# A change to a kernel

A Trainium2 kernel in raw Bass. Each change is traced through the code before it is run; then its result is given, and at the end why.

## The inputs

From the reference program:

~~~python
kernel_name = 'mk_rec_standalone_d1_rec_cafcfc'
_drawn_inputs = setup_inputs
def setup_inputs(seed: int = 0):
    np.random.seed(seed)
    _w = jnp.asarray
    def _rec_inputs():
        import jax
        import jax.numpy as jnp
        _rk = jax.random.key(seed)
        r_cin_inputs = 7.22013e-05 + 1.00017 * jax.random.normal(jax.random.fold_in(_rk, 1), (1024, 32, 64), jnp.float32)
        return r_cin_inputs
    r_cin_inputs = _rec_inputs()
    def _L0_rec_setup():
        import jax, jax.numpy as jnp
        import numpy as np
        FIELD = 32
        DIM = 64
        LAYER_SIZE = (128, 128)
        def _cin(x, weights, biases):
            B, F, D = x.shape
            hidden = x
            finals = []
            n_layers = len(weights)
            for i, (w, b) in enumerate(zip(weights, biases)):
                size = w.shape[0]
                z = jnp.einsum('bhd,bfd->bhfd', hidden, x).reshape(B, hidden.shape[1] * F, D)
                y = jnp.einsum('bcd,oc->bod', z, w) + b[None, :, None]
                y = jax.nn.relu(y)
                if i != n_layers - 1:
                    hidden, direct = (y[:, :size // 2, :], y[:, size // 2:, :])
                else:
                    direct = y
                finals.append(direct)
            return jnp.concatenate(finals, axis=1).sum(-1)
        key = jax.random.key(seed)
        ks = jax.random.split(key, 5)
        B = 4096
        x = jax.random.normal(ks[0], (B, FIELD, DIM), dtype=jnp.float32)
        field_nums = [FIELD]
        params = {}
        for i, size in enumerate(LAYER_SIZE):
            in_ch = field_nums[-1] * field_nums[0]
            fan = 1.0 / np.sqrt(in_ch)
            params[f'w{i}'] = jax.random.uniform(ks[1 + 2 * i % 4], (size, in_ch), minval=-fan, maxval=fan, dtype=jnp.float32)
            params[f'b{i}'] = jax.random.uniform(ks[2 + 2 * i % 4], (size,), minval=-fan, maxval=fan, dtype=jnp.float32)
            field_nums.append(size // 2)
        return {'cin_inputs': x, 'w0': params['w0'], 'b0': params['b0'], 'w1': params['w1'], 'b1': params['b1']}
    _L0_rec_all = _L0_rec_setup()
    _L0_rec_in = {k: v for k, v in _L0_rec_all.items() if k in ('w0', 'b0', 'w1', 'b1', )}
    del _L0_rec_all
    return {
        "r_cin_inputs": r_cin_inputs,
        "L0_rec_w0": _L0_rec_in["w0"],
        "L0_rec_b0": _L0_rec_in["b0"],
        "L0_rec_w1": _L0_rec_in["w1"],
        "L0_rec_b1": _L0_rec_in["b1"],
    }
def setup_inputs(seed=0):
    import zlib
    import numpy as np
    out = dict(_drawn_inputs(seed))
    spreads = {}
    factors = {}
    for name, (base, spread) in spreads.items():
        noise = np.random.default_rng([zlib.crc32(name.encode()), seed]).standard_normal(out[name].shape)
        drawn = base * np.exp(spread * noise) if base else spread * noise
        out[name] = jnp.asarray(drawn.astype(out[name].dtype))
    for name, factor in factors.items():
        out[name] = (out[name] * factor).astype(out[name].dtype)
    return out
~~~

## The kernel

This version passes the check below.

~~~python
from contextlib import ExitStack
import concourse.bass as bass
from concourse import mybir
ALU = mybir.AluOpType
ACT = mybir.ActivationFunctionType
F32 = mybir.dt.float32
F32R = mybir.dt.float32r
AX_X = mybir.AxisListType.X
P = 128
QUAD = 32
BATCH, FIELD, DIM = 1024, 32, 64
SIZE = 128
HID = SIZE // 2
COLS = BATCH * DIM
BANK = 512
C = 2 * BANK
NCHUNK = COLS // C
BPC = C // DIM
CQ = C // 4
T1 = 4
T2 = HID * FIELD // P
NROT = 8
XROWS = NROT - 1 + 3 * 8 + FIELD
RING = 5
ORDER = "22212212212212222222"
KIND_OF = "PVNPNVPNVPNNPVPNVPNN"
STEPS = [(int(a), ORDER[:n].count(a)) for n, a in enumerate(ORDER)]
STEPS1 = [s for s in STEPS if s[0] == 1]
STEPS2 = [s for s in STEPS if s[0] == 2]
KINDS = dict(zip(STEPS, KIND_OF))
POOL, DVE, NATIVE, SPLIT, ANY = "P", "V", "N", "PV", "PVN"
SWAP = T2 // 2
TILE2 = [k if k < SWAP else (k + 1) % NROT for k in range(T2)]
TILE1 = [k + 1 for k in range(T1)]
assert len(STEPS1) == T1 and len(STEPS2) == T2 and SWAP == NROT
RELU2_AFTER, SWAP_AFTER, SQ_AFTER, RELU1_AFTER = 3, 0, 4, 14
RED1_AFTER, RED2_AFTER = 2, 5
SQ_BEFORE_L1 = 3
SUB_LAG = 2
POOL_BEHIND = 0
assert STEPS.index((2, SWAP - 1)) <= RELU1_AFTER
LOW_LAG = 1
class Round:
    def __init__(self, r, parity, prev=None, layer1=True, layer2=True):
        self.r, self.parity, self.prev = r, parity, prev
        self.layer1, self.layer2 = layer1, layer2
        self.steps = STEPS if layer1 and layer2 else STEPS1 if layer1 else STEPS2
    def count(self, n, kinds=ANY):
        here = sum(KINDS[s] in kinds for s in self.steps[:n])
        if not self.layer2:
            return here
        return (sum(KINDS[s] in kinds for s in STEPS1)
                + sum(KINDS[s] in kinds for s in STEPS) * self.r + here)
    def slot(self, n):
        return (n if not self.layer2 else len(STEPS1) + n) % RING
    def back(self, n, k):
        if n >= k:
            return self, n - k
        if self.prev is None:
            return None
        return self.prev.back(len(self.prev.steps) + n, k)
assert len(STEPS) % RING == 0
def rounds(eng, one_round, between=None):
    first = Round(-1, 1, layer2=False)
    one_round(first)
    if between:
        between()
    second = Round(0, 0, first)
    one_round(second)
    one_round(Round(1, 1, second))
    with eng.Fori(1, NCHUNK // 2 - 1) as pair:
        even = Round(2 * pair, 0, Round(2 * pair - 1, 1))
        one_round(even)
        one_round(Round(2 * pair + 1, 1, even))
    before = Round(NCHUNK - 2, 0, Round(NCHUNK - 3, 1))
    one_round(before)
    last = Round(NCHUNK - 1, 1, before, layer1=False)
    one_round(last)
    return last
def wait(eng, sem, value):
    if isinstance(value, int) and value <= 0:
        return
    eng.wait_ge(sem, value)
def build(nc, x2, w1a, w1b, wsq, w2, bias, out_direct, out_top):
    with ExitStack() as ctx:
        def sb(name, shape, dt=F32):
            return ctx.enter_context(nc.sbuf_tensor(name, shape, dt))
        def ps(name, shape):
            return ctx.enter_context(nc.psum_tensor(name, shape, F32))
        def sem(name):
            return ctx.enter_context(nc.semaphore(name))
        x_row = sb("x_row", [P, C])
        x_rot = sb("x_rot", [P, 2, NROT, C])
        x_pack = sb("x_pack", [P, CQ])
        z, zh, zl = sb("z", [P, RING, C]), sb("zh", [P, RING, C], F32R), sb("zl", [P, RING, C], F32R)
        sq, sqh, sql = sb("sq", [P, CQ]), sb("sqh", [P, CQ], F32R), sb("sql", [P, CQ], F32R)
        direct = sb("direct", [P, C // 2])
        top = sb("top", [P, C])
        sum_direct = sb("sum_direct", [P, BATCH // 2])
        sum_top = sb("sum_top", [P, BATCH])
        w1h, w1l = sb("w1h", [P, T1, SIZE], F32R), sb("w1l", [P, T1, SIZE], F32R)
        w2h, w2l = sb("w2h", [P, T2, SIZE], F32R), sb("w2l", [P, T2, SIZE], F32R)
        wqh, wql = sb("wqh", [P, 4, SIZE], F32R), sb("wql", [P, 4, SIZE], F32R)
        natives = [k for layer, k in STEPS2 if KINDS[layer, k] == NATIVE]
        assert all(KINDS[s] != NATIVE for s in STEPS1)
        w2n = sb("w2n", [P, max(1, len(natives)), SIZE])
        biases = sb("biases", [P, 2])
        raw_w2 = x_rot[:, 1, 0:2, :].rearrange("p a (t o) -> p (a t) o", o=SIZE)
        raw_w1a = x_rot[:, 1, 2, 0:T1 * SIZE].rearrange("p (t o) -> p t o", o=SIZE)
        raw_w1b = x_rot[:, 1, 3, 0:T1 * SIZE].rearrange("p (t o) -> p t o", o=SIZE)
        raw_wsq = x_rot[:, 1, 4, 0:4 * SIZE].rearrange("p (g o) -> p g o", o=SIZE)
        folded_w1 = x_rot[:, 1, 5, 0:T1 * SIZE].rearrange("p (t o) -> p t o", o=SIZE)
        y1 = ps("y1", [P, C])
        y2 = ps("y2", [P, C])
        hidden = ps("hidden", [P, C])
        swapped = ps("swapped", [P, C])
        s_weights1 = sem("s_weights1")
        s_weights2 = sem("s_weights2")
        s_folded = sem("s_folded")
        s_w1high = sem("s_w1high")
        s_w1low = sem("s_w1low")
        s_w2high = sem("s_w2high")
        s_w2low = sem("s_w2low")
        s_row = sem("s_row")
        s_pack = sem("s_pack")
        s_rot = [[sem(f"s_rot{par}_{t}") for t in range(NROT)] for par in range(2)]
        s_prod = sem("s_prod")
        s_high = sem("s_high")
        s_low = {POOL: sem("s_low_pool"), DVE: sem("s_low_dve")}
        s_mmhigh = sem("s_mmhigh")
        s_mmlow = sem("s_mmlow")
        s_sq = sem("s_sq")
        s_sql = sem("s_sql")
        s_sqmm = sem("s_sqmm")
        s_hidden = sem("s_hidden")
        s_swapped = sem("s_swapped")
        s_direct = sem("s_direct")
        s_top = sem("s_top")
        s_red1 = sem("s_red1")
        s_red2 = sem("s_red2")
        s_out = sem("s_out")
        s_carry = sem("s_carry")
        W1_HIGH, W2_HIGH = 2, 1 + len(natives)
        def rows_of_x(n, quadrant_step, first=0, width=C):
            at = x2[bass.ds(n * XROWS + first, 1), :]
            return bass.AP(at.tensor, at.offset, [[quadrant_step, 4], [C, QUAD], [1, width]])
        def subtract(eng, R, n):
            who = KINDS[R.steps[n]]
            eng.wait_ge(s_high, R.count(n + 1, SPLIT))
            used = R.back(n, RING)
            if used:
                wait(eng, s_mmlow, used[0].count(used[1] + 1, SPLIT))
            eng.tensor_tensor(zl[:, R.slot(n), :], z[:, R.slot(n), :], zh[:, R.slot(n), :].bitcast(F32),
                              ALU.subtract).then_inc(s_low[who], 1)
        block = ctx.enter_context(nc.Block())
        @block.sync
        def _(sp):
            def load_row(n):
                sp.dma_start(x_row[:, :], rows_of_x(n, 4 * C)).then_inc(s_row, 16)
            def load_pack(n):
                sp.dma_start(x_pack[:, :], rows_of_x(n, CQ, width=CQ)).then_inc(s_pack, 16)
            def load_rot(n, par, t):
                sp.dma_start(x_rot[:, par, t, :], rows_of_x(n, 8 * C, first=t))\
                  .then_inc(s_rot[par][t], 16)
            def carry(sem, value):
                sp.wait_ge(sem, value)
                sp.sem_inc(s_carry, 1)
            load_row(0)
            load_rot(0, 0, 1)
            sp.dma_start(raw_w1a, w1a).then_inc(s_weights1, 16)
            sp.dma_start(raw_w1b, w1b).then_inc(s_weights1, 16)
            load_pack(0)
            sp.dma_start(raw_wsq, wsq).then_inc(s_weights1, 16)
            sp.dma_start(biases[:, :], bias).then_inc(s_weights1, 16)
            for t in range(2, T1 + 1):
                load_rot(0, 0, t)
            sp.dma_start(raw_w2, w2).then_inc(s_weights2, 16)
            for t in [0] + list(range(T1 + 1, NROT)):
                load_rot(0, 0, t)
            def one_round(R):
                for n, (layer, k) in enumerate(R.steps):
                    if layer == 2 and k >= SWAP and not is_late(R):
                        carry(s_prod, R.count(n + 1))
                        load_rot(R.r + 2, R.parity, TILE2[k])
                    if n == SQ_AFTER + 1 and R.layer1 and R.layer2 and not is_late(R):
                        carry(s_sq, 2 * (R.r + 2))
                        load_pack(R.r + 2)
                    if layer == 1 and k == T1 - 1 and not is_late(R):
                        carry(s_prod, R.count(n + 1))
                        load_row(R.r + 2)
            def is_late(R):
                return isinstance(R.r, int) and R.r + 2 >= NCHUNK
            def second_chunk():
                sp.wait_ge(s_w1low, 2)
                sp.wait_ge(s_w2high, W2_HIGH)
                sp.wait_ge(s_w2low, 1)
                for t in TILE1 + [t for t in range(NROT) if t not in TILE1]:
                    load_rot(1, 1, t)
                carry(s_sq, 2)
                load_pack(1)
            rounds(sp, one_round, second_chunk)
            sp.wait_ge(s_red1, NCHUNK)
            sp.dma_start(out_direct, sum_direct[:, :]).then_inc(s_out, 16)
            sp.wait_ge(s_red2, NCHUNK)
            sp.dma_start(out_top, sum_top[:, :]).then_inc(s_out, 16)
            sp.wait_ge(s_out, 32)
        @block.tensor
        def _(pe):
            def high_part(R, n):
                step = layer, k = R.steps[n]
                if k == 0 and layer == 1:
                    wait(pe, s_hidden, 2 * (R.r + 1))
                    wait(pe, s_swapped, 4 * (R.r + 1))
                    wait(pe, s_direct, 2 * (R.r + 1))
                if k == 0 and layer == 2:
                    wait(pe, s_top, R.r)
                if KINDS[step] == NATIVE:
                    pe.wait_ge(s_prod, R.count(n + 1))
                    y, last = (y2, k == T2 - 1)
                    for h in range(2):
                        mm = pe.matmul(y[:, h * BANK:(h + 1) * BANK], w2n[:, natives.index(k), :],
                                       z[:, R.slot(n), h * BANK:(h + 1) * BANK],
                                       start=k == 0, stop=last, skip_group_check=True)
                else:
                    y, wh, wl = (y1, w1h, w1l) if layer == 1 else (y2, w2h, w2l)
                    pe.wait_ge(s_high, R.count(n + 1, SPLIT))
                    for w in (wl, wh):
                        for h in range(2):
                            mm = pe.matmul(y[:, h * BANK:(h + 1) * BANK], w[:, k, :],
                                           zh[:, R.slot(n), h * BANK:(h + 1) * BANK],
                                           start=k == 0 and w is wl, stop=False, skip_group_check=True)
                mm.then_inc(s_mmhigh, 1)
            def low_part(R, n):
                step = layer, k = R.steps[n]
                y, wh = (y1, w1h) if layer == 1 else (y2, w2h)
                pe.wait_ge(s_low[KINDS[step]], R.count(n + 1, KINDS[step]))
                for h in range(2):
                    mm = pe.matmul(y[:, h * BANK:(h + 1) * BANK], wh[:, k, :],
                                   zl[:, R.slot(n), h * BANK:(h + 1) * BANK],
                                   start=False, stop=k == (T1 if layer == 1 else T2) - 1,
                                   skip_group_check=True)
                mm.then_inc(s_mmlow, 1)
            def squares(n):
                pe.wait_ge(s_sql, n + 1)
                for w, part in ((wql, sqh), (wqh, sqh), (wqh, sql)):
                    for g in range(4):
                        mm = pe.matmul(y1[:, g * CQ:(g + 1) * CQ], w[:, g, :], part[:, :],
                                       start=False, stop=False, skip_group_check=True)
                mm.then_inc(s_sqmm, 1)
            def one_round(R):
                for n, step in enumerate(R.steps):
                    if step == (1, SQ_BEFORE_L1):
                        squares(R.r + 1)
                    behind = R.back(n, LOW_LAG)
                    behind = behind and KINDS[behind[0].steps[behind[1]]] != NATIVE \
                        and (behind[0] is R or behind[0].layer2) and behind
                    if behind and KINDS[step] == NATIVE:
                        low_part(*behind)
                    high_part(R, n)
                    if behind and KINDS[step] != NATIVE:
                        low_part(*behind)
                if not R.layer2:
                    low_part(R, len(R.steps) - 1)
            def second_weights():
                pe.wait_ge(s_w2high, W2_HIGH)
                pe.wait_ge(s_w2low, 1)
            pe.wait_ge(s_w1high, W1_HIGH)
            pe.wait_ge(s_w1low, 2)
            rounds(pe, one_round, second_weights)
        @block.scalar
        def _(act):
            def relu_top(R):
                act.wait_ge(s_mmhigh, R.count(len(R.steps)))
                wait(act, s_red2, R.r)
                act.activation(top[:, :], y2[:, :], ACT.Relu, bias=biases[:, 1:2]).then_inc(s_top, 1)
            def relu_layer1(R):
                n = R.r + 1
                act.wait_ge(s_mmlow, R.count(R.steps.index((1, T1 - 1)) + 1, SPLIT))
                if R.layer2:
                    act.wait_ge(s_prod, R.count(R.steps.index((2, SWAP - 1)) + 1))
                for half in range(2):
                    act.activation(hidden[half * HID:(half + 1) * HID, :], y1[0:HID, :],
                                   ACT.Relu, bias=biases[0:HID, 0:1]).then_inc(s_hidden, 1)
                wait(act, s_red1, n)
                for half in range(2):
                    act.activation(direct[half * HID:(half + 1) * HID, :],
                                   y1[HID:P, half * BANK:(half + 1) * BANK],
                                   ACT.Relu, bias=biases[HID:P, 0:1]).then_inc(s_direct, 1)
            def relu_swapped(R):
                if R.prev.layer2:
                    act.wait_ge(s_prod, R.prev.count(len(R.prev.steps)))
                for q in range(4):
                    half = slice((q + 1) % 2 * QUAD, ((q + 1) % 2 + 1) * QUAD)
                    act.activation(swapped[q * QUAD:(q + 1) * QUAD, :], y1[half, :],
                                   ACT.Relu, bias=biases[half, 0:1]).then_inc(s_swapped, 1)
            def square(n):
                act.wait_ge(s_pack, 16 * (n + 1))
                wait(act, s_sqmm, n)
                act.activation(sq[:, :], x_pack[:, :], ACT.Square).then_inc(s_sq, 1)
                act.activation(sqh[:, :], x_pack[:, :], ACT.Square).then_inc(s_sq, 1)
            def one_round(R):
                for n, step in enumerate(R.steps):
                    if KINDS[step] != NATIVE:
                        act.wait_ge(s_prod, R.count(n + 1))
                        used = R.back(n, RING)
                        if used:
                            act.wait_ge(s_mmhigh, used[0].count(used[1] + 1))
                        act.activation(zh[:, R.slot(n), :], z[:, R.slot(n), :], ACT.Copy)\
                           .then_inc(s_high, 1)
                    if n == RELU2_AFTER and R.layer2 and R.prev.layer2:
                        relu_top(R.prev)
                    if n == SWAP_AFTER and R.layer2:
                        relu_swapped(R)
                    if n == SQ_AFTER and R.layer1 and R.layer2:
                        square(R.r + 1)
                    if n == RELU1_AFTER and R.layer1:
                        relu_layer1(R)
                if not R.layer2:
                    relu_layer1(R)
            act.wait_ge(s_weights1, 64)
            act.activation(wqh[:, :, :], raw_wsq, ACT.Copy).then_inc(s_w1high, 1)
            act.wait_ge(s_folded, 1)
            act.activation(w1h[:, :, :], folded_w1, ACT.Copy).then_inc(s_w1high, 1)
            square(0)
            def second_weights():
                act.wait_ge(s_weights2, 16)
                act.activation(w2h[:, :, :], raw_w2, ACT.Copy).then_inc(s_w2high, 1)
                for n, k in enumerate(natives):
                    act.activation(w2n[:, n, :], raw_w2[:, k, :], ACT.Copy).then_inc(s_w2high, 1)
            second_weights()
            relu_top(rounds(act, one_round))
        @block.gpsimd
        def _(pool):
            def low_square(n):
                pool.wait_ge(s_sq, 2 * (n + 1))
                pool.tensor_tensor(sql[:, :], sq[:, :], sqh[:, :].bitcast(F32),
                                   ALU.subtract).then_inc(s_sql, 1)
            def one_round(R):
                for n, step in enumerate(R.steps):
                    if KINDS[step] == POOL:
                        if n + POOL_BEHIND < len(R.steps):
                            pool.wait_ge(s_prod, R.count(n + 1 + POOL_BEHIND))
                        subtract(pool, R, n)
                    if n == SQ_AFTER and R.layer1 and R.layer2:
                        low_square(R.r + 1)
            low_square(0)
            rounds(pool, one_round)
        @block.vector
        def _(dve):
            def loads(R, ahead):
                if isinstance(R.r, int):
                    return 16 * ((R.r + ahead) // 2 + 1)
                return 8 * (R.r - R.parity) + 16 * ((R.parity + ahead) // 2 + 1)
            def product(R, n):
                layer, k = R.steps[n]
                used = R.back(n, RING)
                if used:
                    Q, m = used
                    who = KINDS[Q.steps[m]]
                    if who == NATIVE:
                        dve.wait_ge(s_mmhigh, Q.count(m + 1))
                    else:
                        dve.wait_ge(s_low[who], Q.count(m + 1, who))
                if layer == 1:
                    par = 1 - R.parity
                    if k == 0:
                        dve.wait_ge(s_row, 16 * (R.r + 2))
                    t = TILE1[k]
                    dve.wait_ge(s_rot[par][t], loads(R, 1))
                    row, x = x_row[:, :], x_rot[:, par, t, :]
                else:
                    if k == 0:
                        dve.wait_ge(s_hidden, 2 * (R.r + 1))
                    if k == SWAP:
                        dve.wait_ge(s_swapped, 4 * (R.r + 1))
                    t = TILE2[k]
                    if t not in TILE1 and k < SWAP:
                        dve.wait_ge(s_rot[R.parity][t], loads(R, 0))
                    row, x = hidden if k < SWAP else swapped, x_rot[:, R.parity, t, :]
                    row = row[:, :]
                dve.tensor_tensor(z[:, R.slot(n), :], row, x, ALU.mult).then_inc(s_prod, 1)
            def reduce_direct(R):
                dve.wait_ge(s_direct, 2 * (R.r + 1))
                dve.tensor_reduce(sum_direct[:, bass.ds(R.r * (BPC // 2), BPC // 2)],
                                  direct[:, :].rearrange("p (b d) -> p b d", d=DIM), AX_X, ALU.add)\
                   .then_inc(s_red1, 1)
            def reduce_top(R):
                dve.wait_ge(s_top, R.r + 1)
                dve.tensor_reduce(sum_top[:, bass.ds(R.r * BPC, BPC)],
                                  top[:, :].rearrange("p (b d) -> p b d", d=DIM), AX_X, ALU.add)\
                   .then_inc(s_red2, 1)
            def one_round(R):
                for n in range(len(R.steps)):
                    product(R, n)
                    behind = R.back(n, SUB_LAG)
                    if behind and KINDS[behind[0].steps[behind[1]]] == DVE:
                        subtract(dve, *behind)
                    if R.layer2 and n == RED1_AFTER:
                        reduce_direct(R)
                    if R.layer2 and R.prev.layer2 and n == RED2_AFTER:
                        reduce_top(R.prev)
            dve.wait_ge(s_weights1, 64)
            dve.tensor_tensor(folded_w1, raw_w1a, raw_w1b, ALU.add).then_inc(s_folded, 1)
            dve.wait_ge(s_w1high, W1_HIGH)
            dve.wait_ge(s_folded, 1)
            dve.tensor_tensor(w1l[:, :, :], folded_w1, w1h[:, :, :].bitcast(F32),
                              ALU.subtract).then_inc(s_w1low, 1)
            dve.tensor_tensor(wql[:, :, :], raw_wsq, wqh[:, :, :].bitcast(F32),
                              ALU.subtract).then_inc(s_w1low, 1)
            dve.wait_ge(s_w2high, W2_HIGH)
            dve.tensor_tensor(w2l[:, :, :], raw_w2, w2h[:, :, :].bitcast(F32),
                              ALU.subtract).then_inc(s_w2low, 1)
            last = rounds(dve, one_round)
            reduce_top(last)
def kernel(r_cin_inputs, L0_rec_w0, L0_rec_b0, L0_rec_w1, L0_rec_b1):
    import numpy as np
    import concourse.bacc as bacc
    from concourse.bass_utils import run_bass_kernel_spmd
    x = np.asarray(r_cin_inputs)
    rows = np.ascontiguousarray(x.transpose(1, 0, 2)).reshape(FIELD, COLS)
    x2 = rows[np.arange(XROWS) % FIELD].reshape(XROWS, NCHUNK, C).transpose(1, 0, 2)
    x2 = np.ascontiguousarray(x2).reshape(NCHUNK * XROWS, C)
    p = np.arange(P)
    q, i = p // QUAD, p % QUAD
    w0 = np.asarray(L0_rec_w0).reshape(SIZE, FIELD, FIELD)
    t1 = np.arange(1, T1 + 1)
    row_field = np.broadcast_to((i + 4 * q) % FIELD, (T1, P))
    rot_field = (i[None] + t1[:, None] + 8 * q[None]) % FIELD
    w1a = w0[:, row_field, rot_field].transpose(2, 1, 0)
    w1b = w0[:, rot_field, row_field].transpose(2, 1, 0).copy()
    w1b[3 * QUAD:, T1 - 1, :] = 0
    wsq = np.zeros((P, 4, SIZE), np.float32)
    wsq[p, q] = w0[:, i, i].T
    w1 = np.asarray(L0_rec_w1).reshape(SIZE, HID, FIELD)
    t2 = np.array(TILE2)[:, None]
    swap = QUAD * (np.arange(T2)[:, None] >= SWAP)
    w2 = w1[:, (p + swap) % HID, (i + t2 + 8 * q) % FIELD]
    w2 = w2.transpose(2, 1, 0)
    bias = np.stack([np.asarray(L0_rec_b0), np.asarray(L0_rec_b1)], axis=1)
    arrays = {"x2": x2, "w1a": w1a, "w1b": w1b, "wsq": wsq, "w2": w2, "bias": bias}
    arrays = {k: np.ascontiguousarray(v) for k, v in arrays.items()}
    nc = bacc.Bacc("TRN2", target_bir_lowering=False, num_devices=1)
    args = [nc.dram_tensor(k, v.shape, mybir.dt.from_np(v.dtype), kind="ExternalInput").ap()
            for k, v in arrays.items()]
    out_direct = nc.dram_tensor("out_direct", (P, BATCH // 2), F32, kind="ExternalOutput").ap()
    out_top = nc.dram_tensor("out_top", (P, BATCH), F32, kind="ExternalOutput").ap()
    build(nc, *args, out_direct, out_top)
    got = run_bass_kernel_spmd(nc, [arrays], core_ids=[0]).results[0]
    direct = np.asarray(got["out_direct"]).reshape(2, HID, NCHUNK, BPC // 2).transpose(2, 0, 3, 1)
    direct = direct.reshape(BATCH, HID)
    return np.ascontiguousarray(np.concatenate([direct, np.asarray(got["out_top"]).T], axis=1))
~~~

## The check

Each version is built for the chip and then run in the instruction-level simulator with its race detector on. The run must end, and the outputs must be finite and agree with the reference within bounds. A version can fail by a data race, a semaphore race, a deadlock, NaN or inf, wrong values, a read of memory that it has not written, or a refusal by the build. The simulator fills memory that was never written with NaN and refuses most reads of bytes that still belong to an earlier tile.

## Change 1, to the kernel above

~~~diff
--- before.py
+++ after.py
@@ -22,8 +22,8 @@
 NROT = 8
 XROWS = NROT - 1 + 3 * 8 + FIELD
 RING = 5
-ORDER = "22212212212212222222"
-KIND_OF = "PVNPNVPNVPNNPVPNVPNN"
+ORDER = "12221222122212222222"
+KIND_OF = "VNPNVPNPVNPNVPNPVNPN"
 STEPS = [(int(a), ORDER[:n].count(a)) for n, a in enumerate(ORDER)]
 STEPS1 = [s for s in STEPS if s[0] == 1]
 STEPS2 = [s for s in STEPS if s[0] == 2]
@@ -33,12 +33,12 @@
 TILE2 = [k if k < SWAP else (k + 1) % NROT for k in range(T2)]
 TILE1 = [k + 1 for k in range(T1)]
 assert len(STEPS1) == T1 and len(STEPS2) == T2 and SWAP == NROT
-RELU2_AFTER, SWAP_AFTER, SQ_AFTER, RELU1_AFTER = 3, 0, 4, 14
+RELU2_AFTER, SQ_AFTER, COPY_SWAPPED_AFTER, RELU1_AFTER, COPY_HIDDEN_AFTER = 0, 4, 2, 14, 15
 RED1_AFTER, RED2_AFTER = 2, 5
 SQ_BEFORE_L1 = 3
 SUB_LAG = 2
 POOL_BEHIND = 0
-assert STEPS.index((2, SWAP - 1)) <= RELU1_AFTER
+assert STEPS.index((2, SWAP - 1)) <= COPY_HIDDEN_AFTER
 LOW_LAG = 1
 class Round:
     def __init__(self, r, parity, prev=None, layer1=True, layer2=True):
@@ -94,6 +94,8 @@
         x_pack = sb("x_pack", [P, CQ])
         z, zh, zl = sb("z", [P, RING, C]), sb("zh", [P, RING, C], F32R), sb("zl", [P, RING, C], F32R)
         sq, sqh, sql = sb("sq", [P, CQ]), sb("sqh", [P, CQ], F32R), sb("sql", [P, CQ], F32R)
+        hidden = sb("hidden", [P, C])
+        swapped = sb("swapped", [P, C])
         direct = sb("direct", [P, C // 2])
         top = sb("top", [P, C])
         sum_direct = sb("sum_direct", [P, BATCH // 2])
@@ -112,8 +114,8 @@
         folded_w1 = x_rot[:, 1, 5, 0:T1 * SIZE].rearrange("p (t o) -> p t o", o=SIZE)
         y1 = ps("y1", [P, C])
         y2 = ps("y2", [P, C])
-        hidden = ps("hidden", [P, C])
-        swapped = ps("swapped", [P, C])
+        hidden_ps = ps("hidden_ps", [P, C])
+        swapped_ps = ps("swapped_ps", [P, C])
         s_weights1 = sem("s_weights1")
         s_weights2 = sem("s_weights2")
         s_folded = sem("s_folded")
@@ -134,6 +136,8 @@
         s_sqmm = sem("s_sqmm")
         s_hidden = sem("s_hidden")
         s_swapped = sem("s_swapped")
+        s_hidden_ps = sem("s_hidden_ps")
+        s_swapped_ps = sem("s_swapped_ps")
         s_direct = sem("s_direct")
         s_top = sem("s_top")
         s_red1 = sem("s_red1")
@@ -162,6 +166,12 @@
             def load_rot(n, par, t):
                 sp.dma_start(x_rot[:, par, t, :], rows_of_x(n, 8 * C, first=t))\
                   .then_inc(s_rot[par][t], 16)
+            def swap(R):
+                carry(s_hidden, 2 * (R.r + 2))
+                if R.layer2:
+                    carry(s_swapped_ps, R.r + 1)
+                sp.dma_start(swapped[QUAD:P, :], hidden[0:P - QUAD, :]).then_inc(s_swapped, 16)
+                sp.dma_start(swapped[0:QUAD, :], hidden[P - QUAD:P, :]).then_inc(s_swapped, 16)
             def carry(sem, value):
                 sp.wait_ge(sem, value)
                 sp.sem_inc(s_carry, 1)
@@ -188,6 +198,10 @@
                     if layer == 1 and k == T1 - 1 and not is_late(R):
                         carry(s_prod, R.count(n + 1))
                         load_row(R.r + 2)
+                    if n == RELU1_AFTER and R.layer1:
+                        swap(R)
+                if not R.layer2:
+                    swap(R)
             def is_late(R):
                 return isinstance(R.r, int) and R.r + 2 >= NCHUNK
             def second_chunk():
@@ -210,7 +224,6 @@
                 step = layer, k = R.steps[n]
                 if k == 0 and layer == 1:
                     wait(pe, s_hidden, 2 * (R.r + 1))
-                    wait(pe, s_swapped, 4 * (R.r + 1))
                     wait(pe, s_direct, 2 * (R.r + 1))
                 if k == 0 and layer == 2:
                     wait(pe, s_top, R.r)
@@ -277,7 +290,8 @@
                 n = R.r + 1
                 act.wait_ge(s_mmlow, R.count(R.steps.index((1, T1 - 1)) + 1, SPLIT))
                 if R.layer2:
-                    act.wait_ge(s_prod, R.count(R.steps.index((2, SWAP - 1)) + 1))
+                    act.wait_ge(s_swapped, 32 * n)
+                    act.wait_ge(s_hidden_ps, n)
                 for half in range(2):
                     act.activation(hidden[half * HID:(half + 1) * HID, :], y1[0:HID, :],
                                    ACT.Relu, bias=biases[0:HID, 0:1]).then_inc(s_hidden, 1)
@@ -286,13 +300,16 @@
                     act.activation(direct[half * HID:(half + 1) * HID, :],
                                    y1[HID:P, half * BANK:(half + 1) * BANK],
                                    ACT.Relu, bias=biases[HID:P, 0:1]).then_inc(s_direct, 1)
-            def relu_swapped(R):
+            def copy_hidden(R):
+                act.wait_ge(s_hidden, 2 * (R.r + 2))
+                if R.layer2:
+                    act.wait_ge(s_prod, R.count(R.steps.index((2, SWAP - 1)) + 1))
+                act.activation(hidden_ps[:, :], hidden[:, :], ACT.Copy).then_inc(s_hidden_ps, 1)
+            def copy_swapped(R):
+                act.wait_ge(s_swapped, 32 * (R.r + 1))
                 if R.prev.layer2:
                     act.wait_ge(s_prod, R.prev.count(len(R.prev.steps)))
-                for q in range(4):
-                    half = slice((q + 1) % 2 * QUAD, ((q + 1) % 2 + 1) * QUAD)
-                    act.activation(swapped[q * QUAD:(q + 1) * QUAD, :], y1[half, :],
-                                   ACT.Relu, bias=biases[half, 0:1]).then_inc(s_swapped, 1)
+                act.activation(swapped_ps[:, :], swapped[:, :], ACT.Copy).then_inc(s_swapped_ps, 1)
             def square(n):
                 act.wait_ge(s_pack, 16 * (n + 1))
                 wait(act, s_sqmm, n)
@@ -309,14 +326,17 @@
                            .then_inc(s_high, 1)
                     if n == RELU2_AFTER and R.layer2 and R.prev.layer2:
                         relu_top(R.prev)
-                    if n == SWAP_AFTER and R.layer2:
-                        relu_swapped(R)
+                    if n == COPY_SWAPPED_AFTER and R.layer2:
+                        copy_swapped(R)
                     if n == SQ_AFTER and R.layer1 and R.layer2:
                         square(R.r + 1)
                     if n == RELU1_AFTER and R.layer1:
                         relu_layer1(R)
+                    if n == COPY_HIDDEN_AFTER and R.layer1:
+                        copy_hidden(R)
                 if not R.layer2:
                     relu_layer1(R)
+                    copy_hidden(R)
             act.wait_ge(s_weights1, 64)
             act.activation(wqh[:, :, :], raw_wsq, ACT.Copy).then_inc(s_w1high, 1)
             act.wait_ge(s_folded, 1)
@@ -370,13 +390,13 @@
                     row, x = x_row[:, :], x_rot[:, par, t, :]
                 else:
                     if k == 0:
-                        dve.wait_ge(s_hidden, 2 * (R.r + 1))
+                        dve.wait_ge(s_hidden_ps, R.r + 1)
                     if k == SWAP:
-                        dve.wait_ge(s_swapped, 4 * (R.r + 1))
+                        dve.wait_ge(s_swapped_ps, R.r + 1)
                     t = TILE2[k]
                     if t not in TILE1 and k < SWAP:
                         dve.wait_ge(s_rot[R.parity][t], loads(R, 0))
-                    row, x = hidden if k < SWAP else swapped, x_rot[:, R.parity, t, :]
+                    row, x = hidden_ps if k < SWAP else swapped_ps, x_rot[:, R.parity, t, :]
                     row = row[:, :]
                 dve.tensor_tensor(z[:, R.slot(n), :], row, x, ALU.mult).then_inc(s_prod, 1)
             def reduce_direct(R):
~~~

### Trace

1. Hunks in order.
 - `ORDER`/`KIND_OF`: step sequence, engine kinds, ring slots.
 - `RELU2_AFTER` 3 to 0; `SWAP_AFTER` gone; `COPY_SWAPPED_AFTER` 2, `COPY_HIDDEN_AFTER` 15; the assert follows.
 - `hidden`, `swapped` become SBUF [128, 1024] fp32; PSUM gets `hidden_ps`, `swapped_ps`.
 - New semaphores `s_hidden_ps`, `s_swapped_ps`.
 - SP: new `swap(R)`, two DMAs on `s_swapped`, called at step 14 and at the end of the first round.
 - PE: the `s_swapped` wait before y1 restarts is removed.
 - ACT: new waits in `relu_layer1`; `relu_swapped` replaced by `copy_hidden` and `copy_swapped`; call sites changed.
 - DVE: layer-2 operands and waits move to the `_ps` tensors.

2. Step table. `ORDER` has 1s at indices 0, 4, 8, 12 and sixteen 2s. Layer-2 k=0 is at index 1, k=7 at 10, k=8 at 11, k=15 at 19. All four layer-1 steps have kind V; in the old strings indices 3, 6, 9, 12 were all P. Natives are indices 1, 3, 6, 9, 11, 14, 17, 19: eight, as before, so `W2_HIGH` is 9 on both sides. No layer-1 step is native, and the new assert reads 10 <= 15, so the Python asserts hold.

3. Space and operands. Growth is 8 KiB per partition in SBUF; the sum is roughly 180 KiB against about 208 usable. PSUM holds y1, y2, `hidden_ps`, `swapped_ps`, two banks each: 8 banks, exactly full. The DMAs touch only SBUF, and ACT does the PSUM writes in fp32. The DVE product takes one PSUM input (`hidden_ps`) and one SBUF input, within the Trainium skill's PSUM page rule of at most one PSUM tensor input. No refusal shows.

4. Buffer reuse in the steady state. Can `relu_layer1` of round 5 overwrite `hidden` while the swap DMA reads it? It waits `s_swapped` at 32*6 = 192. Rounds -1 to 4 each add 32, giving 192 with chunk 5's swap complete, so the reads are over. `act.wait_ge(s_hidden_ps, n)` covers the other reader. Can the swap DMA overwrite `swapped` before ACT has copied it? `carry(s_swapped_ps, R.r + 1)` asks for 6 in round 5, and `copy_swapped` has run six times by then. `hidden_ps` is rewritten only after `s_prod` has counted step 10, its last reader.

5. The removed PE wait. `wait(pe, s_swapped, ...)` protected y1 while `relu_swapped` read it. That reader is gone; y1's remaining readers are the two `hidden` and two `direct` activations, and both semaphores are still waited on by PE.

6. A middle round's low parts. Step 12 (V) is subtracted by DVE after product 14, since `SUB_LAG` is 2. Product 14 needs slot step 9 (native, `s_mmhigh`). PE issues low part 12 at step 13, after high 13. ACT's `relu_layer1` at step 14 waits for it; nothing up to product 14 waits for that relu. This closes without a cycle.

7. The first round by hand, Round(-1), `STEPS1` only, 4 steps, kinds V V V V. DVE runs products 0 to 3. After each comes `behind = R.back(n, SUB_LAG)`: n=0 and n=1 give None because `prev` is None; n=2 gives step 0; n=3 gives step 1. So DVE performs only two subtractions in this round, and `s_low_dve` stops at 2. Formerly the kind was P, and Pool subtracted each step with no lag, so all four were finished in the round.

8. Where do subtractions 2 and 3 happen? In Round(0): at n=0, `R.back(0, 2)` is `prev.back(4, 2)`, that is first-round step 2; at n=1 it is step 3. In `one_round` of DVE, `product(R, n)` stands before `subtract(dve, *behind)`. So subtraction 2 lies behind Round(0) product 0, and subtraction 3 behind Round(0) product 1. Can those products start without the first round's result?

9. Product 0 of Round(0): layer 1, k=0, `par = 1 - R.parity` = 1, t = 1. It waits `s_row` at 32, which SP's `load_row(1)` meets, because it is issued after `s_prod` reaches 4 and before `swap`. It then waits `s_rot[1][1]` at `loads(R, 1)` = 16*((0+1)//2+1) = 16. The only issue of `load_rot(1, 1, 1)` is in `second_chunk`, which `rounds` calls after `one_round(first)`. SP's `one_round(first)` now ends with `swap(R)`, whose first line is `carry(s_hidden, 2 * (R.r + 2))`, a wait for 2.

10. Who raises `s_hidden` to 2? Only ACT's `relu_layer1(first)`. It waits `s_mmlow` at `R.count(4, SPLIT)` = 4. PE's `low_part(first, 2)` waits `s_low["V"]` at `R.count(3, "V")` = 3, but that semaphore stands at 2. `low_part(first, 3)` would need 4. So PE halts with at most two low increments and ACT waits at `s_mmlow` 4.

11. The cycle: DVE waits for `s_rot[1][1]`; SP would issue that load after `s_hidden` 2; ACT would raise that after `s_mmlow` 4; PE needs `s_low_dve` at 3, then 4; DVE would give those after the product at which it waits. Could another engine break it? Pool executes `subtract` only for kind P, and the first round has none. No other line increments `s_low_dve`.

12. A second cycle is independent of SP. Round(0) product 1 is layer 2, k=0, and waits `dve.wait_ge(s_hidden_ps, R.r + 1)`, that is 1. `copy_hidden(first)` needs `s_hidden` 2, which needs `low_part(first, 3)`, which needs subtraction 3, which stands after product 1 on the same engine. Even with the parity-1 loads present, DVE would halt here.

13. Anything earlier? Up to that point the weight preparation, the first loads and the square path keep their waits, and their kinds did not matter. The first round's ring slots 0 to 3 are fresh. `swapped` is neither read nor written before the halt, so no unwritten bytes are read and no new race is met.

14. The last round, for completeness: Round(63) has only `STEPS2`; `copy_swapped` at n=2 waits `s_swapped` 32*64, matching 64 swaps from rounds -1 to 62. Those counts balance, though execution would not get there.

15. Weighing: the steady-state handovers hold, but the start-up handover cannot complete on any schedule, because layer-1 subtractions moved to DVE with a lag that crosses into Round(0). The forecast is a hang, with DVE, SP, ACT and PE waiting on each other just after the first round's four products.

Verdict before the run: it deadlocks (chance of passing: 2 in 100).

### Result

The version deadlocked.

~~~text
DeadlockException: Deadlock detected!
simulate(): machine quiescent with 21 timeline(s) still parked — deadlock:
  core 0 I-1408: parked on SemWait { wait: SyncWait { sync_type: semaphore, id: 130, ant_name: Some("s_mmlow"), wait_mode: sem_ge_imm, wait_value: Some(4), wait_reg: None }, receive_overhead_ns: 8 }
  core 0 I-1841: parked on SemWait { wait: SyncWait { sync_type: semaphore, id: 125, ant_name: Some("s_prod"), wait_mode: sem_ge_imm, wait_value: Some(7), wait_reg: None }, receive_overhead_ns: 8 }
  core 0 I-2141: parked on SemWait { wait: SyncWait { sync_type: semaphore, id: 118, ant_name: Some("s_rot1_1"), wait_mode: sem_ge_imm, wait_value: Some(16), wait_reg: None }, receive_overhead_ns: 7 }
[cut]
~~~

## Trying a fix

Steps 7 to 12 found this: `s_mmlow` parked at 4 and `s_rot1_1` at 16 are that cycle's ACT and DVE waits. The first round must finish its own last `SUB_LAG` subtractions on DVE, and Round(0) must not repeat them, as PE already does with `low_part`.

~~~diff
--- before.py
+++ after.py
@@ -414,5 +414,6 @@
                     product(R, n)
                     behind = R.back(n, SUB_LAG)
-                    if behind and KINDS[behind[0].steps[behind[1]]] == DVE:
+                    if behind and (behind[0] is R or behind[0].layer2) \
+                            and KINDS[behind[0].steps[behind[1]]] == DVE:
                         subtract(dve, *behind)
                     if R.layer2 and n == RED1_AFTER:
@@ -420,4 +421,8 @@
                     if R.layer2 and R.prev.layer2 and n == RED2_AFTER:
                         reduce_top(R.prev)
+                if not R.layer2:
+                    for n in range(len(R.steps) - SUB_LAG, len(R.steps)):
+                        if KINDS[R.steps[n]] == DVE:
+                            subtract(dve, R, n)
             dve.wait_ge(s_weights1, 64)
             dve.tensor_tensor(folded_w1, raw_w1a, raw_w1b, ALU.add).then_inc(s_folded, 1)
~~~

`s_low_dve` reaches 4 inside the first round, so `s_mmlow` reaches 4, `s_hidden` 2 and `s_hidden_ps` 1, and SP can issue `load_rot(1, 1, 1)`. The guard keeps each subtraction single, so later counts match. The flush needs only `s_high` 3 and 4, which ACT raises before its relu. The last round ends in P and N and leaves no subtraction owing. The residual risk is a hidden fault in the untested handovers, such as the swap DMAs; their counts balance. Chance of passing: 89 in 100.

The patched version passed the check.

The run confirms that the start-up completes and that the handovers through `hidden_ps`, `swapped_ps` and the swap DMAs pass the check; the patched version was not run on a chip. The patch cures the fault. It gives up the lag across the first round's end, but product 0's load already depended on those subtractions. Setting the layer-1 kinds back to P would mend it elsewhere, untested, and take back part of the change.

## Why change 1 failed

The rule comes from the code: an engine runs its stream in order, and `wait_ge` holds it there. Work deferred behind such a wait cannot be what that wait depends on. A chip would hang as well, since these waits can never be met.

Before the change, Pool subtracted each layer-1 step with no lag, so the first round left no subtraction to Round(0).

The trace in hindsight. Steps 7 to 12 decided it, and they hold. The run of the failing version bears out the first cycle, in steps 9 to 11. Step 12's second cycle follows from the code and was not run alone. The patched version has neither cycle, and its pass agrees with the handovers and counts that steps 4, 5, 6 and 14 found sound.

To carry over. When a change of order or of engine gives an engine more lagged work, run the short first round by hand and check that no deferred item falls behind a wait that depends on that item. Check too that a new wait before a DMA in that round does not hold back a later load on which the increment it waits for depends.
